# A change to a kernel

A Trainium2 kernel in raw Bass. Each change is traced through the code before it is run; then its result is given, and at the end why.

## The inputs

The reference program's inputs, by name, type and shape:

~~~text
L0_attn_x: float32 [8, 1024, 128]
L0_attn_cos: float32 [256, 128]
L0_attn_sin: float32 [256, 128]
L0_attn_Wq: float32 [128, 1024]
L0_attn_Wk: float32 [128, 3072]
L0_attn_Wv: float32 [128, 3072]
L0_attn_Wb: float32 [128, 24]
L0_attn_Wa: float32 [128, 8]
L0_attn_A_log: float32 [8]
L0_attn_dt_bias: float32 [8]
L0_attn_conv_q: float32 [1024, 4]
L0_attn_conv_k: float32 [3072, 4]
L0_attn_conv_v: float32 [3072, 4]
L0_attn_Wg: float32 [128, 1024]
L0_attn_rms_weight: float32 [128]
L0_attn_Wo: float32 [1024, 128]
L0_ffn_centroids: float32 [8, 128]
L0_ffn_Wp: float32 [128, 128]
L0_ffn_bp: float32 [128]
L0_ffn_W1: float32 [8, 128, 512]
L0_ffn_b1: float32 [8, 512]
L0_ffn_W2: float32 [8, 512, 128]
L0_ffn_b2: float32 [8, 128]
~~~

## The kernel

This version passes the check below. Parts that the changes do not touch are left out, as marked.

~~~python
from contextlib import ExitStack
import concourse.bass as bass
from concourse import mybir
ALU = mybir.AluOpType
ACT = mybir.ActivationFunctionType
AX = mybir.AxisListType
F32 = mybir.dt.float32
F32R = mybir.dt.float32r
P = 128
NB, NT = 8, 1024
NHEAD = 8
NHH = 3
TAPS = 4
HALO = TAPS - 1
CT = 32
R = CT * NHH
LH = 4
NL = NHEAD // LH
NSC = NB * NT // P
CPS = P // CT
NCH = NSC * CPS
TILES = NHEAD * (1 + 2 * NHH)
TPS = TILES // CPS
# ... lines 24 to 35 stand in the diff
EPS_LN = 1e-5
NE, FF = 8, 512
FC = NE * FF // P
FT = 512
FQ = FT // P
MAX_NORM = 0.95
def need(eng, sem, value):
    if isinstance(value, int) and value <= 0:
        return
    eng.wait_ge(sem, value)
def known(value, low, high):
    return not isinstance(value, int) or low <= value < high
def over(ap, shape, axis):
    return ap.unsqueeze(axis).broadcast_to(shape)
# ... lines 50 to 57 left out
def attn_consts():
# ... lines 59 to 62 left out
    after = (k[:, None] > tok[None, :]).astype(np.float32)
# ... lines 64 to 74 left out
    ident = np.eye(P, dtype=np.float32)
# ... lines 76 to 82 left out
C_ID, C_AFTER, C_UPTO, C_EARLY, C_FIRST = 0, P, 2 * P, 3 * P, 4 * P
# ... lines 84 to 88 left out
def attention_part(nc, x, Wq, Wk, Wv, Wb, Wa, A_log, dt_bias, conv_q, conv_k, conv_v, Wg, rms_weight, Wo,
                   consts, x1):
    ctx = ExitStack()
    with ctx:
        def sb(name, shape, dt=F32):
            return ctx.enter_context(nc.sbuf_tensor(name, shape, dt))
# ... lines 95 to 98 left out
        def sems(name, n=NL):
            return [sem(f"{name}{k}") for k in range(n)]
        xf = x.rearrange("b t d -> (b t) d")
        C = sb("C", [P, C_ALL])
        ident = C[:, C_ID:C_ID + P]
        after = C[R:P, C_AFTER:C_AFTER + R]
# ... lines 105 to 112 left out
        WG = sb("WG", [P, NHEAD * P])
# ... lines 114 to 120 left out
        ones = sb("ones", [P, P])
        BETA = sb("BETA", [P, NCH, NHEAD])
        TAIL = sb("TAIL", [P, NCH, NHEAD])
        HEADD = sb("HEADD", [P, NCH, NHEAD])
        WHOLE = sb("WHOLE", [P, NCH, NHEAD])
        G = TAIL
        pctx = ExitStack()
        with pctx:
# ... lines 129 to 136 left out
            Y = psb("Y", [P, NCH, NHEAD])
# ... lines 138 to 151 left out
            with nc.Block() as block:
                @block.sync
                def _(sp):
# ... lines 155 to 167 left out
                    sp.dma_start(WG[:, :], Wg).then_inc(w_in, 16)
# ... lines 169 to 178 left out
                def _(pool):
                    pool.memset(WALL[:, :, :], 0.0).then_inc(wz, 1)
                    pool.memset(ones[:, :], 1.0).then_inc(wz, 1)
# ... lines 182 to 209 left out
                def _(act):
                    act.wait_ge(w_in, 16 * NW)
                    act.activation(AEXP[:, :], AEXP[:, :], ACT.Exp).then_inc(ta, 1)
                    with act.Fori(0, NLOAD // 2) as t:
                        for b in range(2):
                            n = 2 * t + b
                            act.wait_ge(xlt_ps, n + 1)
                            act.activation(XLT[:, b], PXT[:, b], ACT.Copy).then_inc(xlt_sb, 1)
                            act.wait_ge(raw_sb, n + 1)
                            act.activation(BETA[:, bass.ds(n * 16, 16), :], RAW[:, b, :, 0:NHEAD], ACT.Tanh, scale=0.5).then_inc(bt_sb, 1)
                    act.wait_ge(tv, 1)
                    act.activation(flat(U_), flat(U_), ACT.Exp, scale=-1.0).then_inc(ta, 1)
                    for k in range(12):
                        to = (HEADD, TAIL, WHOLE)[k % 3]
                        m = R if k % 3 == 1 else P
                        act.wait_ge(tab_ps, k + 1)
                        act.activation(flat(to)[0:m, 512 * (k // 3):512 * (k // 3) + 512], PTB[0:m, k % 2], ACT.Exp).then_inc(tab_sb, 1)
                @block.vector
                def _(dve):
                    dve.wait_ge(w_in, 16 * NW)
                    def load(t):
                        for b in range(2):
# ... lines 232 to 236 left out
                            dve.tensor_tensor(Y[:, bass.ds(n * 16, 16), :], RAW[:, b, :, NHEAD:2 * NHEAD],
                                              over(DTB[:, :], [P, 16, NHEAD], 1), ALU.add).then_inc(aw_sb, 1)
# ... lines 239 to 245 left out
                    dve.tensor_scalar(z2, u, 2.0, None, ALU.add).then_inc(tv, 1)
# ... lines 247 to 254 left out
                    for s, c in enumerate((13, 11, 9, 7, 5, 3)):
                        dve.wait_ge(tv, 6 + s)
                        dve.scalar_tensor_tensor(g, g, 1.0 / c, z2, ALU.add, ALU.mult).then_inc(tv, 1)
                    dve.wait_ge(tv, 12)
                    dve.scalar_tensor_tensor(g, g, 1.0, z, ALU.add, ALU.mult).then_inc(prep, 1)
                    dve.tensor_scalar(y, y, 0.0, None, ALU.max).then_inc(prep, 1)
                    dve.wait_ge(prep, 2)
                    dve.scalar_tensor_tensor(g, g, 2.0, y, ALU.mult, ALU.add).then_inc(prep, 1)
                    dve.tensor_scalar(AEXP[:, :], AEXP[:, :], -1.0, None, ALU.mult).then_inc(prep, 1)
                    dve.wait_ge(prep, 4)
                    dve.tensor_tensor(G[:, :, :], G[:, :, :], over(AEXP[:, :], [P, NCH, NHEAD], 1), ALU.mult).then_inc(tv, 1)
                    dve.wait_ge(tv, 13)
                    firsts = G[R:R + 1, 0:NCH:NT // CT, :]
                    dve.tensor_scalar(firsts, firsts, -30000.0, None, ALU.add).then_inc(tv, 2)
                    dve.wait_ge(bt_sb, NLOAD)
                    dve.tensor_scalar(flat(BETA), flat(BETA), 1.0, None, ALU.add).then_inc(prep, 1)
                    dve.tensor_scalar(WO[:, :, :], WO[:, :, :], rms[:, 0:1], None, ALU.mult)
                    dve.wait_ge(prep, 5)
                    dve.wait_ge(tab_sb, 12)
                    dve.tensor_scalar(flat(HEADD), flat(HEADD), sign, None, ALU.mult)
                    dve.tensor_tensor(flat(TAIL)[0:R], flat(TAIL)[0:R], flat(BETA)[0:R], ALU.mult).then_inc(prep, 1)
                    dve.wait_ge(prep, 6)
        XR = sb("XR", [P, 2, P])
        XRES = sb("XRES", [P, 2, P])
        XT = sb("XT", [P, 2, HALO + P])
# ... lines 280 to 286 stand in the diff
        R2 = sb("R2", [P, NL, LH])
        S1 = sb("S1", [P, NL, LH])
# ... lines 289 to 295 stand in the diff
        VP = sb("VP", [P, NL, 2, LH, P])
        UM = [sb(f"UM{m}", [R, NL, LH, R], F32R) for m in range(3)]
        Y1, YA, YB, XB, VB = (sb(name, [R, NL, LH, R], F32R) for name in ("Y1", "YA", "YB", "XB", "VB"))
        IDR = sb("IDR", [R, R], F32R)
        YF = sb("YF", [R, NL, LH, R])
        BZ = sb("BZ", [P, NL, LH, P])
        S = sb("S", [P, NHEAD, P])
        GSIL = sb("GSIL", [P, 2, NHEAD, P])
        SSO = sb("SSO", [P, NHEAD])
        FA = sb("FA", [P, NHEAD])
        FB = sb("FB", [P, NHEAD])
        OG = sb("OG", [P, NHEAD, P])
        OGT = sb("OGT", [P, NHEAD, P])
        YL = sb("YL", [P, P])
        ST = sb("ST", [P, 6])
        MV = sb("MV", [P, 2])
        RS = sb("RS", [P, 1])
        X1 = sb("X1", [P, 2, P])
        spare = sb("spare", [P, 1])
        PP = pb("PP", [P, 2, 512])
        PI = pb("PI", [P, NL, 2, 512])
# ... lines 317 to 324 stand in the diff
        READY = 3 + NL * 2 * (1 + LH)
# ... lines 326 to 335 stand in the diff
             "ogt_ps", "ogt_sb"))
        sso_sb, fa_sb, fb_sb, og_sb, wo_ps, y_sb, st_sb, mv_sb, rs_sb, x1_sb = (sem(n) for n in (
            "sso_sb", "fa_sb", "fb_sb", "og_sb", "wo_ps", "y_sb", "st_sb", "mv_sb", "rs_sb", "x1_sb"))
        def all_steps(eng, program):
            for i in range(4):
                for c in range(CPS):
                    program(i, i % 2, c)
            with eng.Fori(2, NSC // 2) as t:
                for half in range(2):
                    for c in range(CPS):
                        program(2 * t + half, half, c)
            for i in range(NSC, NSC + 2):
                for c in range(CPS):
                    program(i, i % 2, c)
        def bufs(k):
            m = level(k)
            return (Y1, YB, YA)[m], (YA, YB, YA)[m], (YB, YA, YB)[m]
        def target(k, group):
            _, t, w = bufs(k)
            return {"XY": XB, "W": w, "Wt": VB, "V": VB, "T": t, "Y": w, "X": XB, "R": VB, "N": YF}[group]
        def tiles(k):
            before = sum(SLOT_TILES[:k])
            return range(before, before + SLOT_TILES[k])
        def lagged(i, half, m):
# ... lines 360 to 362 left out
        with nc.Block() as block:
            @block.sync
            def _(sp):
                def rows(i):
# ... lines 367 to 369 left out
                def program(i, half, c):
                    if c == 0 and known(i + 1, 1, NSC):
                        need(sp, xt_ps, i)
                        sp.dma_start(XR[:, 1 - half], rows((i + 1) % NSC)).then_inc(xr_in[1 - half], 16)
                    if c == 0 and known(i - 2, 0, NSC):
                        need(sp, y_sb, i - 2)
                        sp.dma_start(XRES[:, half], rows(i - 2)).then_inc(xres_in[half], 16)
                    if c == 3 and known(i - 2, 0, NSC):
                        sp.wait_ge(x1_sb, i - 1)
                        sp.dma_start(out_rows(i - 2), X1[:, half]).then_inc(x1_out[half], 16)
                sp.dma_start(XR[:, 0], rows(0)).then_inc(xr_in[0], 16)
                all_steps(sp, program)
                for b in range(2):
                    sp.wait_ge(x1_out[b], 16 * (NSC // 2))
            @block.tensor
            def _(pe):
                def transpose_x(i, half):
                    pe.wait_ge(xr_in[half], 16 * ((i + 2 - half) // 2) if isinstance(i, int) else 8 * (i + 2 - half))
                    pe.transpose(PG[:, 0, 0:P], XR[:, half], ident).then_inc(xt_ps, 1)
                def project(i, half, m):
                    kind, hh, h = tile_of(m)
                    T = TILES * i + m
                    if m == 0:
                        pe.wait_ge(xt_sb, 2 * i + 2)
                    need(pe, taps_sb, 3 * (T - 1))
                    w = {"q": WQ[:, h], "k": WK[:, hh * NHEAD + h], "v": WV[:, hh * NHEAD + h]}[kind]
                    pe.matmul(ptile(m), w, XT[:, half], start=True, stop=True).then_inc(proj_ps, 1)
                def invert(w, par, k, l):
                    need(pe, inva_sb[l], NA * w + groups(k, True))
                    need(pe, invd_sb[l], ND * w + groups(k, False))
                    if k == 0:
                        pe.wait_ge(y1_sb[l], w + 1)
                    if "W" in STAGES[k]:
                        pe.wait_ge((um0_sb, um1_sb, um2_sb)[level(k)][l], w + 1)
                    y, t, wb = bufs(k)
                    for g, group in enumerate(STAGES[k]):
                        for h in range(LH):
                            to = inv(l, g)[:, h]
                            if group == "XY":
                                mm = pe.transpose(to, f32(y, l)[:, h], ident[0:R, 0:R])
                            elif group == "W":
                                mm = pe.matmul(to, UM[level(k)][:, l, h], XB[:, l, h], start=True, stop=True)
                            elif group == "Wt":
                                mm = pe.matmul(to, XB[:, l, h], UM[level(k)][:, l, h], start=True, stop=True)
                            elif group == "V":
                                mm = pe.matmul(to, VB[:, l, h], wb[:, l, h], start=True, stop=True)
                            elif group == "T":
                                mm = pe.matmul(to, wb[:, l, h], y[:, l, h], start=True, stop=True)
                            elif group == "Y":
                                mm = pe.matmul(to, VB[:, l, h], t[:, l, h], start=True, stop=True)
                            elif group == "X":
                                mm = pe.matmul(to, t[:, l, h], VB[:, l, h], start=True, stop=True)
                            elif group == "R":
# ... lines 423 to 430 stand in the diff
                    prep, invn, run = n - 4, n - 5, n - 6
                    sc = (1 - half)
                    rc, rs = (c - 2) % 4, (half if c < 2 else 1 - half)
                    do_prep, do_inv, do_run = (known(w, 0, NCH) for w in (prep, invn, run))
                    do_post = known(i - 2, 0, NSC)
                    here, ahead = known(i, 0, NSC), known(i + 1, 1, NSC)
                    for k in range(NST):
                        for l in range(NL):
                            if do_inv:
                                invert(invn, (c + 1) % 2, k, l)
                            if do_run and k == 0:
                                need(pe, vp_sb[l], run + 2 if not isinstance(run, int) else min(run + 2, NCH))
                                if c == 0:
                                    pe.wait_ge(ex_sb[l], i if not isinstance(i, int) else min(i, NSC))
                                if c == 2 and do_post:
                                    pe.wait_ge((y_sb, ogt_sb[1])[l], i - 1)
                                need(pe, s_sb[l], run)
                                for h in range(LH):
# ... lines 449 to 455 stand in the diff
                                mm.then_inc(z_ps[l], 1)
                            if do_run and k == 2:
                                pe.wait_ge(z_sb[l], run + 1)
                                for h in range(LH):
# ... lines 460 to 513 stand in the diff
                            if c == 3 and k == 10 and here:
                                pe.wait_ge(gm_sb[l], i + 1)
                                if do_prep:
                                    pe.wait_ge(vp_sb[l], prep + 1)
                                else:
                                    pe.wait_ge(gsil_sb[l], i + 1)
                                    if l == 0:
                                        pe.wait_ge(xt_sb, 2 * i + 3)
                                pe.matmul(PG[0:R, l], after, GM[l], start=True, stop=True).then_inc(d_ps[l], 1)
                            if c == 1 and k == 10 and do_post:
                                pe.wait_ge(og_sb, i - 1)
                                if do_prep:
                                    pe.wait_ge(vp_sb[l], prep + 1)
                                else:
                                    pe.wait_ge(s_sb[l], run + 1)
                                for h in range(LH):
                                    mm = pe.transpose(pgh(l)[:, h], OG[:, l * LH + h], ident)
                                mm.then_inc(ogt_ps[l], 1)
                            if c == 1 and k == 11 and l == 1 and do_post:
                                for m in range(NL):
                                    pe.wait_ge(ogt_sb[m], i - 1)
                                for h in range(NHEAD):
                                    mm = pe.matmul(PG[:, 0, 0:P], OGT[:, h], WO[:, h], start=(h == 0), stop=(h == NHEAD - 1))
# ... lines 537 to 543 left out
            def _(act):
                def silu(j, jh, m):
                    T = TILES * j + m
                    kind, hh, h = tile_of(m)
                    act.wait_ge(taps_sb, 3 * (T + 1))
                    if kind != "v":
                        for l in range(NL):
                            need(act, ks_ps[l], CPS * (j - 1))
                    if kind == "v":
                        to = VT[:, jh, h, :, CT * hh:CT * hh + CT]
                    elif kind == "k":
                        to = KQ[:, jh, h, :, CT * hh:CT * hh + CT]
                    else:
                        to = KQ[:, jh, h, :, R:P]
                    act.activation(to, CY[:, m % 4].rearrange("p (c t) -> p c t", c=CPS), ACT.Silu).then_inc(kqv_sb, 1)
                def tap0(i, half, m):
                    T = TILES * i + m
                    kind, hh, h = tile_of(m)
                    cw = {"q": CWQ[:, h], "k": CWK[:, hh * NHEAD + h], "v": CWV[:, hh * NHEAD + h]}[kind]
                    act.wait_ge(proj_ps, T + 1)
                    need(act, kqv_sb, T - 3)
# ... lines 565 to 574 stand in the diff
                    prep, invn, run = n - 4, n - 5, n - 6
                    rc = (c - 2) % 4
                    do_prep, do_inv, do_run = (known(w, 0, NCH) for w in (prep, invn, run))
                    do_post = known(i - 2, 0, NSC)
                    for k in range(NST):
                        for l in range(NL):
                            if do_inv:
                                inv_out(invn, k, l)
                            if l < len(tiles(k)):
                                j, jh, m = lagged(i, half, TPS * c + tiles(k)[l] - 2)
                                if tile_known(j):
                                    silu(j, jh, m)
                            if do_run and k == 1:
                                act.wait_ge(z_ps[l], run + 1)
                                act.activation(BZ[0:R, l], pgh(l, R), ACT.Copy).then_inc(z_sb[l], 1)
                            if do_run and k == 2:
                                act.wait_ge(o_ps[l], run + 1)
                                if c == 2 and do_post:
                                    act.wait_ge(ogt_ps[l], i - 1)
                                rows = slice(CT * rc, CT * rc + CT)
                                act.activation(OG[rows, l * LH:(l + 1) * LH], pgh(l)[rows], ACT.Copy).then_inc(oc_sb[l], 1)
                            if c == 1 and k == 3 and do_post:
                                act.wait_ge(oc_sb[l], run + 1)
                                if l == 0:
                                    need(act, fa_sb, 2 * (i - 2))
                                    need(act, wo_ps, i - 2)
# ... lines 601 to 609 stand in the diff
                                need(act, b_sb[l], prep - 1)
                                for h in range(LH):
                                    op = act.activation(VP[0:R, l, c % 2, h], pgh(l, R)[:, h], ACT.Copy, scale=RT[0:R, l, h:h + 1])
                                op.then_inc(vp_sb[l], 1)
                            if c == 3 and k == 10 and known(i, 0, NSC):
                                act.wait_ge(d_ps[l], i + 1)
                                if do_prep:
                                    for m in range(NL):
                                        act.wait_ge(e2_sb[m], prep + 1)
                                act.activation(EX[:, 2 * l:2 * l + 2].rearrange("p c h t -> p (c h t)"), PG[0:R, l], ACT.Exp).then_inc(ex_sb[l], 1)
                            if c == 1 and k == 10 and do_post:
                                act.wait_ge(ogt_ps[l], i - 1)
                                need(act, wo_ps, i - 2)
                                act.activation(OGT[:, l * LH:(l + 1) * LH], pgh(l), ACT.Copy).then_inc(ogt_sb[l], 1)
                            if l < len(tiles(k)) and tile_known(i):
                                tap0(i, half, TPS * c + tiles(k)[l])
                all_steps(act, program)
            @block.vector
            def _(dve):
                def tap(j, m, s):
                    T = TILES * j + m
                    kind, hh, h = tile_of(m)
                    cw = {"q": CWQ[:, h], "k": CWK[:, hh * NHEAD + h], "v": CWV[:, hh * NHEAD + h]}[kind]
                    dve.wait_ge(tap0_sb, T + 1)
                    need(dve, taps_sb, 3 * T + s - 1)
                    dve.scalar_tensor_tensor(CY[:, m % 4], ptile(m)[:, s:s + P], cw[:, s:s + 1], CY[:, m % 4],
# ... lines 636 to 642 stand in the diff
                        eye = over(ident[0:R, 0:R], [R, LH, R], 1)
                        if group == "V":
# ... lines 645 to 650 stand in the diff
                            op = dve.tensor_copy(to, inv(l, g))
                        op.then_inc(invd_sb[l], 1)
                def program(i, half, c):
                    n = 4 * i + c
                    prep, invn, run = n - 4, n - 5, n - 6
                    do_prep, do_inv, do_run = (known(w, 0, NCH) for w in (prep, invn, run))
                    q = i - 2
                    do_post = known(q, 0, NSC)
                    for k in range(NST):
                        lag = [lagged(i, half, TPS * c + m - 1) for m in tiles(k)]
                        lag = [(j, m) for j, _, m in lag if tile_known(j)]
                        for l in range(NL):
                            if do_inv:
# ... lines 664 to 671 stand in the diff
                                need(dve, s_ps[l], run)
                                for h in range(LH):
# ... lines 674 to 720 stand in the diff
                                dve.tensor_tensor(YL[:, :], PG[:, 0, 0:P], XRES[:, half], ALU.add).then_inc(y_sb, 1)
                            if do_post and c == 2 and l == 0 and k == 1:
                                dve.wait_ge(y_sb, q + 1)
                                dve.bn_stats(ST[:, :], YL[:, :]).then_inc(st_sb, 1)
                                dve.wait_ge(st_sb, q + 1)
                                dve.memset(spare[:, :], 0.0)
                                dve.bn_aggr(MV[:, :], ST[:, :]).then_inc(mv_sb, 1)
                                dve.wait_ge(mv_sb, 2 * q + 1)
                                dve.tensor_scalar(MV[:, 1:2], MV[:, 1:2], EPS_LN, None, ALU.add).then_inc(mv_sb, 1)
                            if do_post and c == 2 and l == 0 and k == 10:
                                dve.wait_ge(rs_sb, q + 1)
                                need(dve, x1_out[half], 8 * (q - half) if not isinstance(q, int) else 16 * (q // 2))
# ... lines 733 to 741 stand in the diff
                    dve.tensor_scalar(XT[:, half, 0:HALO], XT[:, 1 - half, P:], C[:, bass.ds(C_KEEP + i % NSC, 1)],
                                      None, ALU.mult).then_inc(xt_sb, 1)
                dve.memset(XT[:, :, :], 0.0).then_inc(ready, 1)
                dve.memset(S[:, :, :], 0.0).then_inc(ready, 1)
                for l in range(NL):
                    for b in range(2):
                        dve.memset(VP[R:P, l, b], 0.0).then_inc(ready, 1)
                        for h in range(LH):
                            dve.tensor_copy(U[R:P, l, b, h, R:P], ident[R:P, R:P]).then_inc(ready, 1)
                dve.tensor_copy(IDR[:, :], ident[0:R, 0:R]).then_inc(ready, 1)
                dve.wait_ge(ready, READY)
                x_in(0, 0)
                all_steps(dve, program)
            @block.gpsimd
            def _(pool):
                def blocks(w, m, l, par):
                    need(pool, inv_ps[l], NG * (w - 1) + groups(3 * m + 2))
                    return pool.tensor_tensor(UM[m][:, l], U[0:R, l, par, :, 0:R], over(merge[m], [R, LH, R], 1), ALU.mult)
# ... lines 760 to 774 stand in the diff
                        for l in range(NL):
                            blocks(prep - 1, 2, l, (c + 1) % 2).then_inc(um2_sb[l], 1)
                    if do_prep:
                        for l in range(NL):
                            heads = slice(l * LH, (l + 1) * LH)
                            pool.wait_ge(r2_sb[l], prep + 1)
                            pool.tensor_tensor(S1[0:R, l], R2[0:R, l], BETA[0:R, prep, heads], ALU.mult).then_inc(s1_sb[l], 1)
                            need(pool, kd_sb[l], prep)
                            pool.tensor_tensor(KDS[0:R, l], R2[0:R, l], TAIL[0:R, prep, heads], ALU.mult).then_inc(kds_sb[l], 1)
                            pool.wait_ge(ex_sb[c // 2], i)
                            pool.wait_ge(s1_sb[l], prep + 1)
# ... lines 786 to 792 stand in the diff
                                                        over(earlier[:, CT * s:CT * s + CT], [R, LH, CT], 1), ALU.mult)
                            op.then_inc(em_sb[l], 1)
                        for l in range(NL):
                            pool.wait_ge(sse_sb[l], 2 * prep + 1)
                            need(pool, vp_sb[l], prep)
                            pool.tensor_tensor(RT[:, l], SSE[:, l], half4[:, 0:LH], ALU.pow).then_inc(rt_sb[l], 1)
                    if c == 3 and known(i, 0, NSC):
                        for l in range(NL):
                            need(pool, ex_sb[l], i)
                            if do_prep:
                                pool.wait_ge(rt_sb[1], prep + 1)
                                pool.wait_ge(em_sb[1], prep + 1)
                            for b in range(2):
                                op = pool.tensor_tensor(GM[l][:, NHEAD * b:NHEAD * b + NHEAD], over(G[R:P, 4 * i + 2 * l + b], [CT, NHEAD, CT], 2),
                                                        over(upto[:, 0:CT], [CT, NHEAD, CT], 1), ALU.mult)
                            op.then_inc(gm_sb[l], 1)
                            pool.wait_ge(gm_sb[l], i + 1)
                    if c == 1 and do_post:
                        pool.wait_ge(fa_sb, 2 * (i - 1))
                        need(pool, og_sb, i - 2)
                        pool.tensor_tensor(FB[:, :], FA[:, :], mhalf[:, :], ALU.pow).then_inc(fb_sb, 1)
                    if c == 2 and do_post:
                        pool.wait_ge(mv_sb, 2 * (i - 1))
                        need(pool, x1_sb, i - 2)
                        pool.tensor_tensor(RS[:, :], MV[:, 1:2], mhalf[:, 0:1], ALU.pow).then_inc(rs_sb, 1)
                    if do_prep:
                        for l in range(NL):
                            pool.wait_ge(u_sb[l], prep + 1)
                            pool.tensor_tensor(EM[0:R, l, :, 0:R], U[0:R, l, c % 2, :, 0:R], over(first, [R, LH, R], 1), ALU.mult).then_inc(seed_sb[l], 1)
                            pool.wait_ge(seed_sb[l], prep + 1)
                            need(pool, invd_sb[l], ND * (prep - 1) + groups(3, False))
                            pool.tensor_tensor(Y1[:, l], EM[0:R, l, :, 0:R], over(ident[0:R, 0:R], [R, LH, R], 1), ALU.add).then_inc(y1_sb[l], 1)
                            blocks(prep, 0, l, c % 2).then_inc(um0_sb[l], 1)
                all_steps(pool, program)
def ffn_part(nc, x1, cent, Wp, bp, W1, b1, W2, b2, consts, out):
    ctx = ExitStack()
    with ctx:
        def sb(name, shape):
            return ctx.enter_context(nc.sbuf_tensor(name, shape, F32))
# ... lines 832 to 837 left out
        C = sb("Cf", [P, C_ALL])
        ident = C[:, C_ID:C_ID + P]
# ... lines 840 to 889 left out
        with nc.Block() as block:
# ... lines 891 to 921 left out
            def _(pe):
# ... lines 923 to 925 left out
                pe.transpose(PC[:, 0:NE], CEN[:, :], ident[0:NE, 0:NE]).then_inc(cen_ps, 1)
# ... lines 927 to 942 left out
                def step(t, b):
# ... lines 944 to 948 left out
                    pe.wait_ge(xt_sb, u + 1)
# ... lines 950 to 977 left out
            def _(act):
                act.wait_ge(w_in, 16 * NWF)
                act.activation(CSQ[:, :], CEN[:, :], ACT.Square, accum_out=cs[:, 0:1]).then_inc(cen, 1)
# ... lines 981 to 985 left out
                def step(t, b):
# ... lines 987 to 990 left out
                    act.activation(XH2[:, :], PR[:, :], ACT.Square, bias=BP[:, 0:1]).then_inc(xh2_sb, 1)
# ... lines 992 to 1017 left out
            def _(dve):
# ... lines 1019 to 1033 left out
                dve.tensor_scalar(CNS[:, 1], CNS[:, 0], -1.0, 1.0, ALU.mult, ALU.add).then_inc(rt, ROUTE - 2)
# ... lines 1035 to 1041 left out
                def step(t, b):
                    u = 2 * t + b
                    dve.wait_ge(xt_ps, u + 1)
                    dve.tensor_copy(XIT[:, b], PT[:, :]).then_inc(xt_sb, 1)
# ... lines 1046 to 1049 left out
                    dve.tensor_tensor(ACC[:, b].rearrange("p q d -> p (q d)"), PC[:, :], XI[:, b].rearrange("p q d -> p (q d)"),
                                      ALU.add).then_inc(acc_sb, 1)
# ... lines 1052 to 1063 left out
                    dve.tensor_scalar(VE[:, :], MV[:, :, 1], EPS_LN, None, ALU.add).then_inc(ln, 1)
# ... lines 1065 to 1152 left out
~~~

## The check

Each version is built for the chip and then run in the instruction-level simulator with its race detector on. The run must end, and the outputs must be finite and agree with the reference within bounds. A version can fail by a data race, a semaphore race, a deadlock, NaN or inf, wrong values, a read of memory that it has not written, or a refusal by the build. The simulator fills memory that was never written with NaN and refuses most reads of bytes that still belong to an earlier tile.

## Change 1, to the kernel above

~~~diff
--- before.py
+++ after.py
@@ -24,12 +24,13 @@
 STAGES = [("XY",)] + 3 * [("W", "Wt"), ("V", "T"), ("Y", "X")] + [("R",), ("N",)]
 NST = len(STAGES)
 NG = sum(len(s) for s in STAGES)
-ON_ACT = ("XY", "W", "Wt", "X", "N")
 SLOT_TILES = [1] * 10 + [2, 2]
 def level(k):
     return min(max(k - 1, 0) // 3, 2)
+def on_act(k, group):
+    return group in ("XY", "W", "Wt", "X") or (k, group) == (3, "Y")
 def groups(k, act=None):
-    return sum(act is None or (g in ON_ACT) == act for s in STAGES[:k] for g in s)
+    return sum(act is None or on_act(j, g) == act for j in range(k) for g in STAGES[j])
 NA, ND = groups(NST, True), groups(NST, False)
 EPS_L2 = 1e-6
 EPS_RMS = 1e-5
@@ -280,7 +281,8 @@
         KQ = sb("KQ", [P, 2, NHEAD, CPS, P])
         VT = sb("VT", [P, 2, NHEAD, CPS, R])
         CY = sb("CY", [P, 4, P])
-        SQ = sb("SQ", [P, NL, LH, P])
+        EM = sb("EM", [P, NL, LH, P])
+        SSQ = sb("SSQ", [P, NL, LH])
         SSE = sb("SSE", [P, NL, LH])
         QSE = sb("QSE", [P, 2, NHEAD])
         RT = sb("RT", [P, NL, LH])
@@ -289,7 +291,6 @@
         KDS = sb("KDS", [P, NL, LH])
         EX = sb("EX", [R, CPS, NHEAD, CT])
         E2 = sb("E2", [R, NL, LH, CT])
-        EM = SQ
         U = sb("U", [P, NL, 2, LH, P])
         KD = sb("KD", [P, NL, 2, LH, P])
         GM = [KD[R:P, l, 0].rearrange("p h (a t) -> p (h a) t", t=CT) for l in range(NL)]
@@ -317,8 +318,6 @@
         PG = pb("PG", [P, NL, 512])
         pgh = lambda l, m=P: PG[0:m, l].rearrange("p (h c) -> p h c", h=LH)
         inv = lambda l, g: PI[0:R, l, g, 0:LH * R].rearrange("p (h c) -> p h c", h=LH)
-        PSS = [PG[:, l, 0:LH] for l in range(NL)]
-        PSQ = [PG[:, l, LH:2 * LH] for l in range(NL)]
         f32 = lambda t, l: t[:, l].bitcast(F32)
         ptile = lambda m: PP[:, m % 2, 0:HALO + P]
         ready = sem("ready")
@@ -326,10 +325,10 @@
         xr_in, xres_in, x1_out = sems("xr_in", 2), sems("xres_in", 2), sems("x1_out", 2)
         xt_ps, xt_sb, proj_ps, tap0_sb, taps_sb, kqv_sb = (sem(n) for n in (
             "xt_ps", "xt_sb", "proj_ps", "tap0_sb", "taps_sb", "kqv_sb"))
-        (sq_sb, ss_ps, gm_sb, d_ps, ex_sb, sse_sb, r2_sb, rt_sb, s1_sb, kds_sb, e2_sb, em_sb, seed_sb, y1_sb,
+        (ssq_sb, gm_sb, d_ps, ex_sb, sse_sb, r2_sb, rt_sb, s1_sb, kds_sb, e2_sb, em_sb, seed_sb, y1_sb,
          kk_ps, u_sb, kr_ps, kd_sb, vr_ps, vp_sb, ks_ps, b_sb, z_ps, z_sb, o_ps, oc_sb, s_ps, s_sb,
          inv_ps, inva_sb, invd_sb, gate_ps, um0_sb, um1_sb, um2_sb, gsil_sb, ogt_ps, ogt_sb) = (sems(n) for n in (
-             "sq_sb", "ss_ps", "gm_sb", "d_ps", "ex_sb", "sse_sb", "r2_sb", "rt_sb", "s1_sb", "kds_sb", "e2_sb",
+             "ssq_sb", "gm_sb", "d_ps", "ex_sb", "sse_sb", "r2_sb", "rt_sb", "s1_sb", "kds_sb", "e2_sb",
              "em_sb", "seed_sb", "y1_sb", "kk_ps", "u_sb", "kr_ps", "kd_sb", "vr_ps", "vp_sb", "ks_ps", "b_sb",
              "z_ps", "z_sb", "o_ps", "oc_sb", "s_ps", "s_sb", "inv_ps", "inva_sb", "invd_sb", "gate_ps",
              "um0_sb", "um1_sb", "um2_sb", "gsil_sb",
@@ -423,8 +422,7 @@
                                 pe.matmul(to, IDR[:, :], XB[:, l, h], start=True, stop=False)
                                 mm = pe.matmul(to, U[0:R, l, par, h, 0:R], f32(XB, l)[:, h], start=False, stop=True)
                             else:
-                                pe.matmul(to, IDR[:, :], YB[:, l, h], start=True, stop=False)
-                                mm = pe.matmul(to, VB[:, l, h], YB[:, l, h], start=False, stop=True)
+                                mm = pe.matmul(to, VB[:, l, h], YB[:, l, h], start=True, stop=True)
                         mm.then_inc(inv_ps[l], 1)
                 def program(i, half, c):
                     n = 4 * i + c
@@ -449,7 +447,7 @@
                                     mm = pe.matmul(pgh(l)[:, h], KQ[:, rs, l * LH + h, rc], S[:, l * LH + h], start=True, stop=True)
                                 mm.then_inc(ks_ps[l], 1)
                             if do_run and k == 1:
-                                pe.wait_ge(inva_sb[l], NA * (run + 1))
+                                pe.wait_ge(invd_sb[l], ND * (run + 1))
                                 pe.wait_ge(b_sb[l], run + 1)
                                 for h in range(LH):
                                     mm = pe.matmul(pgh(l, R)[:, h], YF[:, l, h], BZ[0:R, l, h], start=True, stop=True)
@@ -460,54 +458,46 @@
                                     mm = pe.matmul(pgh(l)[CT * rc:CT * rc + CT, h], U[:, l, c % 2, h, R:P], BZ[:, l, h],
                                                    start=True, stop=True)
                                 mm.then_inc(o_ps[l], 1)
-                            if do_prep and k == 3:
+                            if do_run and k == 3:
+                                pe.wait_ge(oc_sb[l], run + 1)
+                                for h in range(LH):
+                                    mm = pe.matmul(pgh(l)[:, h], KD[0:R, l, c % 2, h], BZ[0:R, l, h], start=True, stop=True)
+                                mm.then_inc(s_ps[l], 1)
+                            if do_prep and k == 4:
                                 if do_run:
-                                    pe.wait_ge(oc_sb[l], run + 1)
+                                    pe.wait_ge(s_sb[l], run + 1)
                                 else:
                                     need(pe, vp_sb[l], prep)
                                     if c == 0:
                                         pe.wait_ge(ex_sb[l], i)
-                                pe.wait_ge(sq_sb[l], prep + 1)
-                                for h in range(LH):
-                                    pe.matmul(PSS[l][:, h:h + 1], SQ[:, l, h], ones[:, 0:1], start=True, stop=True)
-                                    mm = pe.matmul(PSQ[l][CT * c:CT * c + CT, h:h + 1], SQ[:, l, h, R:P], ones[:, 0:1], start=True, stop=True)
-                                mm.then_inc(ss_ps[l], 1)
-                            if do_run and k == 4:
+                                pe.wait_ge(kqv_sb, TILES * i)
+                                for h in range(LH):
+                                    mm = pe.transpose(pgh(l)[:, h], KQ[:, sc, l * LH + h, c], ident)
+                                mm.then_inc(kr_ps[l], 1)
+                            if c == 3 and k == 6 and here:
                                 if do_prep:
-                                    pe.wait_ge(sse_sb[l], 2 * prep + 2)
+                                    pe.wait_ge(kd_sb[l], prep + 1)
+                                elif do_run:
+                                    pe.wait_ge(s_sb[l], run + 1)
+                                pe.matmul(PG[:, l], XT[:, half, HALO:], WG[:, l * 512:(l + 1) * 512], start=True, stop=True).then_inc(gate_ps[l], 1)
+                            if c == 3 and k == 8 and l == 0 and ahead:
+                                if do_prep:
+                                    pe.wait_ge(u_sb[0], prep + 1)
                                 else:
-                                    pe.wait_ge(oc_sb[l], run + 1)
-                                for h in range(LH):
-                                    mm = pe.matmul(pgh(l)[:, h], KD[0:R, l, c % 2, h], BZ[0:R, l, h], start=True, stop=True)
-                                mm.then_inc(s_ps[l], 1)
-                            if c == 3 and k == 5 and here:
-                                if do_run:
-                                    pe.wait_ge(s_sb[l], run + 1)
-                                elif do_prep:
-                                    pe.wait_ge(sse_sb[l], 2 * prep + 2)
-                                pe.matmul(PG[:, l], XT[:, half, HALO:], WG[:, l * 512:(l + 1) * 512], start=True, stop=True).then_inc(gate_ps[l], 1)
-                            if c == 3 and k == 6 and l == 0 and ahead:
-                                pe.wait_ge(gsil_sb[0], i + 1)
+                                    pe.wait_ge(gsil_sb[0], i + 1)
                                 transpose_x(i + 1, 1 - half)
                             if do_prep and k == 7:
-                                pe.wait_ge(sse_sb[l], 2 * prep + 2)
-                                if do_run:
-                                    pe.wait_ge(s_sb[l], run + 1)
+                                pe.wait_ge(kd_sb[l], prep + 1)
                                 if c == 3 and here:
                                     pe.wait_ge(gsil_sb[l], i + 1)
-                                if c == 3 and l == 0 and ahead:
-                                    pe.wait_ge(xt_sb, 2 * i + 3)
                                 for h in range(LH):
                                     kq = KQ[:, sc, l * LH + h, c]
                                     mm = pe.matmul(pgh(l, R)[:, h], kq[:, 0:R], kq, start=True, stop=True)
                                 mm.then_inc(kk_ps[l], 1)
-                            if do_prep and k == 8:
+                            if do_prep and k == 9:
                                 pe.wait_ge(u_sb[l], prep + 1)
-                                for h in range(LH):
-                                    mm = pe.transpose(pgh(l, R)[:, h], KQ[:, sc, l * LH + h, c, 0:R], ident)
-                                mm.then_inc(kr_ps[l], 1)
-                            if do_prep and k == 9:
-                                pe.wait_ge(kd_sb[l], prep + 1)
+                                if c == 3 and l == 0 and ahead:
+                                    pe.wait_ge(xt_sb, 2 * i + 3)
                                 for h in range(LH):
                                     mm = pe.transpose(pgh(l, R)[:, h], VT[:, sc, l * LH + h, c], ident)
                                 mm.then_inc(vr_ps[l], 1)
@@ -565,10 +555,8 @@
                     act.activation(CY[:, m % 4], ptile(m)[:, 0:P], ACT.Copy, scale=cw[:, 0:1]).then_inc(tap0_sb, 1)
                 def inv_out(w, k, l):
                     for g, group in enumerate(STAGES[k]):
-                        if group in ON_ACT:
+                        if on_act(k, group):
                             act.wait_ge(inv_ps[l], NG * w + groups(k) + g + 1)
-                            if group == "N":
-                                need(act, z_ps[l], w)
                             act.activation(target(k, group)[:, l], inv(l, g), ACT.Copy).then_inc(inva_sb[l], 1)
                 def program(i, half, c):
                     n = 4 * i + c
@@ -601,9 +589,22 @@
                                 for h in range(l * LH, (l + 1) * LH):
                                     op = act.activation(OGT[:, h], OG[:, h], ACT.Square, accum_out=SSO[:, h:h + 1])
                                 op.then_inc(sso_sb, 1)
-                            if c == 3 and k == 5 and known(i, 0, NSC):
+                            if do_prep and k == 4:
+                                act.wait_ge(kr_ps[l], prep + 1)
+                                need(act, y1_sb[l], prep)
+                                need(act, sse_sb[l], 2 * prep)
+                                for h in range(LH):
+                                    op = act.activation(EM[:, l, h], pgh(l)[:, h], ACT.Square, accum_out=SSQ[:, l, h:h + 1])
+                                op.then_inc(ssq_sb[l], 1)
+                            if c == 3 and k == 6 and known(i, 0, NSC):
                                 act.wait_ge(gate_ps[l], i + 1)
                                 act.activation(GSIL[:, half, l * LH:(l + 1) * LH], pgh(l), ACT.Silu).then_inc(gsil_sb[l], 1)
+                            if do_prep and k == 5:
+                                act.wait_ge(kds_sb[l], prep + 1)
+                                need(act, s_ps[l], prep - 1)
+                                for h in range(LH):
+                                    op = act.activation(KD[0:R, l, c % 2, h], pgh(l, R)[:, h], ACT.Copy, scale=KDS[0:R, l, h:h + 1])
+                                op.then_inc(kd_sb[l], 1)
                             if do_prep and k == 9:
                                 act.wait_ge(vr_ps[l], prep + 1)
                                 act.wait_ge(rt_sb[l], prep + 1)
@@ -636,7 +637,7 @@
                                              ALU.mult, ALU.add).then_inc(taps_sb, 1)
                 def inv_out(w, k, l):
                     for g, group in enumerate(STAGES[k]):
-                        if group in ON_ACT:
+                        if on_act(k, group):
                             continue
                         dve.wait_ge(inv_ps[l], NG * w + groups(k) + g + 1)
                         to = target(k, group)[:, l]
@@ -645,6 +646,9 @@
                             op = dve.tensor_tensor(to, inv(l, g), eye, ALU.add)
                         elif group == "T":
                             op = dve.tensor_tensor(to, f32(bufs(k)[0], l), inv(l, g), ALU.add)
+                        elif group == "N":
+                            need(dve, z_ps[l], w)
+                            op = dve.tensor_tensor(to, f32(YB, l), inv(l, g), ALU.add)
                         elif group == "R":
                             op = dve.scalar_tensor_tensor(to, inv(l, g), -1.0, eye, ALU.mult, ALU.add)
                         else:
@@ -664,8 +668,10 @@
                                 inv_out(invn, k, l)
                             if lag and l == 0:
                                 tap(*lag[0], 1)
-                            if lag and l == 1:
+                            if len(lag) == 1 and l == 1:
                                 tap(*lag[0], 3)
+                            if len(lag) == 2 and l == 1:
+                                tap(*lag[1], 1)
                             if do_run and k == 0:
                                 dve.wait_ge(ks_ps[l], run + 1)
                                 dve.wait_ge(vp_sb[l], run + 1)
@@ -674,47 +680,42 @@
                                     op = dve.scalar_tensor_tensor(BZ[:, l, h], pgh(l)[:, h], HEADD[:, run, l * LH + h:l * LH + h + 1],
                                                                   VP[:, l, c % 2, h], ALU.mult, ALU.add)
                                 op.then_inc(b_sb[l], 1)
-                            if do_prep and k == 3:
-                                dve.wait_ge(ss_ps[l], prep + 1)
+                            if do_prep and k == 4:
+                                dve.wait_ge(ssq_sb[l], prep + 1)
                                 need(dve, rt_sb[l], prep)
-                                dve.tensor_scalar(SSE[:, l], PSS[l], EPS_L2, None, ALU.add).then_inc(sse_sb[l], 1)
+                                dve.tensor_scalar(SSE[:, l], SSQ[:, l], EPS_L2, None, ALU.add).then_inc(sse_sb[l], 1)
                                 rows = slice(CT * c, CT * c + CT)
-                                dve.tensor_scalar(QSE[rows, 1 - half, l * LH:(l + 1) * LH], PSQ[l][rows], EPS_L2, None, ALU.add).then_inc(sse_sb[l], 1)
+                                dve.tensor_scalar(QSE[rows, 1 - half, l * LH:(l + 1) * LH], SSQ[R:P, l], EPS_L2, None, ALU.add).then_inc(sse_sb[l], 1)
                                 dve.wait_ge(sse_sb[l], 2 * prep + 1)
                                 need(dve, kds_sb[l], prep)
                                 dve.reciprocal(R2[0:R, l], SSE[0:R, l]).then_inc(r2_sb[l], 1)
-                            if do_run and k == 4:
+                            if do_run and k == 3:
                                 dve.wait_ge(s_ps[l], run + 1)
                                 for h in range(LH):
                                     hd = l * LH + h
                                     op = dve.scalar_tensor_tensor(S[:, hd], S[:, hd], WHOLE[:, run, hd:hd + 1], pgh(l)[:, h],
                                                                   ALU.mult, ALU.add)
                                 op.then_inc(s_sb[l], 1)
-                            if c == 3 and k == 6 and l == 0 and known(i + 1, 1, NSC):
+                            if c == 3 and k == 8 and l == 0 and known(i + 1, 1, NSC):
                                 x_in(i + 1, 1 - half)
+                            if do_post and c == 1 and k == 7:
+                                dve.wait_ge(fb_sb, q + 1)
+                                dve.wait_ge(gsil_sb[1], q + 1)
+                                for h in range(l * LH, (l + 1) * LH):
+                                    op = dve.scalar_tensor_tensor(OG[:, h], OG[:, h], FB[:, h:h + 1], GSIL[:, half, h], ALU.mult, ALU.mult)
+                                if l == 1:
+                                    op.then_inc(og_sb, 1)
                             if do_prep and k == 7:
                                 dve.wait_ge(kk_ps[l], prep + 1)
                                 dve.wait_ge(em_sb[l], prep + 1)
                                 need(dve, o_ps[l], prep - 1)
                                 dve.tensor_tensor(U[0:R, l, c % 2], pgh(l, R), EM[0:R, l], ALU.mult).then_inc(u_sb[l], 1)
-                            if do_prep and k == 8:
-                                dve.wait_ge(kr_ps[l], prep + 1)
-                                dve.wait_ge(kds_sb[l], prep + 1)
-                                need(dve, s_ps[l], prep - 1)
-                                dve.tensor_tensor(KD[0:R, l, c % 2], pgh(l, R), over(KDS[0:R, l], [R, LH, P], 2), ALU.mult).then_inc(kd_sb[l], 1)
                             if do_post and c == 1 and k == 5 and l == 0:
                                 dve.wait_ge(sso_sb, 2 * q + 2)
                                 need(dve, fb_sb, q)
                                 dve.tensor_scalar(FA[:, :], QSE[:, half], EPS_RMS * P, None, ALU.mult).then_inc(fa_sb, 1)
                                 dve.wait_ge(fa_sb, 2 * q + 1)
                                 dve.scalar_tensor_tensor(FA[:, :], SSO[:, :], 1.0 / P, FA[:, :], ALU.mult, ALU.add).then_inc(fa_sb, 1)
-                            if do_post and c == 1 and k == 9:
-                                dve.wait_ge(fb_sb, q + 1)
-                                dve.wait_ge(gsil_sb[1], q + 1)
-                                for h in range(l * LH, (l + 1) * LH):
-                                    op = dve.scalar_tensor_tensor(OG[:, h], OG[:, h], FB[:, h:h + 1], GSIL[:, half, h], ALU.mult, ALU.mult)
-                                if l == 1:
-                                    op.then_inc(og_sb, 1)
                             if do_post and c == 1 and k == 11 and l == 1:
                                 dve.wait_ge(wo_ps, q + 1)
                                 dve.wait_ge(xres_in[half], 8 * (q + 2 - half) if not isinstance(q, int) else 16 * ((q + 2) // 2))
@@ -733,9 +734,10 @@
                                 dve.tensor_scalar(X1[:, half], YL[:, :], MV[:, 0:1], RS[:, 0:1], ALU.subtract, ALU.mult).then_inc(x1_sb, 1)
                             if lag and l == 0:
                                 tap(*lag[0], 2)
-                        if len(lag) > 1:
-                            for s in (1, 2, 3):
-                                tap(*lag[1], s)
+                            if len(lag) == 2:
+                                if l == 1:
+                                    tap(*lag[1], 2)
+                                tap(*lag[l], 3)
                 def x_in(i, half):
                     dve.wait_ge(xt_ps, i + 1)
                     dve.tensor_copy(XT[:, half, HALO:], PG[:, 0, 0:P]).then_inc(xt_sb, 1)
@@ -760,15 +762,7 @@
                 def program(i, half, c):
                     n = 4 * i + c
                     prep = n - 4
-                    sc = 1 - half
                     do_prep, do_post = known(prep, 0, NCH), known(i - 2, 0, NSC)
-                    if do_prep:
-                        for l in range(NL):
-                            heads = slice(l * LH, (l + 1) * LH)
-                            pool.wait_ge(kqv_sb, TILES * i)
-                            need(pool, y1_sb[l], prep)
-                            kq = KQ[:, sc, heads, c]
-                            pool.tensor_tensor(SQ[:, l], kq, kq, ALU.mult).then_inc(sq_sb[l], 1)
                     if known(prep - 1, 0, NCH):
                         for l in range(NL):
                             blocks(prep - 1, 1, l, (c + 1) % 2).then_inc(um1_sb[l], 1)
@@ -786,7 +780,7 @@
                             need(pool, em_sb[l], prep)
                             pool.tensor_tensor(E2[:, l], EX[:, c, heads], over(S1[0:R, l], [R, LH, CT], 2), ALU.mult).then_inc(e2_sb[l], 1)
                             pool.wait_ge(e2_sb[l], prep + 1)
-                            pool.wait_ge(ss_ps[l], prep + 1)
+                            pool.wait_ge(ssq_sb[l], prep + 1)
                             need(pool, u_sb[l], prep)
                             for s in range(P // CT):
                                 op = pool.tensor_tensor(EM[0:R, l, :, CT * s:CT * s + CT], E2[:, l],
~~~

### Trace

1. Hunks in order.
   - `on_act(k, group)` replaces `ON_ACT`: "N" moves to Vector, "Y" of stage 3 moves to Scalar.
   - `SQ` becomes `EM` under its own name; `SSQ [P, NL, LH]` is added (32 bytes a partition). The alias and `PSS`/`PSQ` go.
   - Semaphores `sq_sb`, `ss_ps` go; `ssq_sb` comes.
   - PE: N is one matmul; z waits on `invd_sb`; s moves to k=3; `kr` becomes a full 128-wide transpose at k=4; gate moves to k=6, x transpose to k=8; kk stays at 7; vr stays at 9 with new waits.
   - ACT: Square with `accum_out` at k=4, KD at k=5, gate Silu at k=6.
   - DVE: N add, SSE/QSE from `SSQ`, s at k=3, x_in at k=8, OG at k=7, taps reordered.
   - Pool: SQ product removed, EM waits on `ssq_sb`.

2. Group counts. Stages hold 1 + 18 + 2 = 21 groups. ACT: XY 1, W 3, Wt 3, X 3, Y 1 = 11. DVE: V 3, T 3, Y 2, R, N = 10. The old split was 11 and 10 too. `groups(3, False)` is still 2 (V, T of k=2), so Pool's wait before `Y1` keeps its meaning.

3. Y of stage 3 on ACT. Level is 0, so `w` = YB. Its readers before the overwrite are the k=2 matmuls; ACT waits for `inv_ps` of k=3, issued later on PE, and the Trainium skill's TensorE page says matmuls complete in program order. The next reader is PE at k=4, after `need(pe, inva_sb[l], NA * w + groups(k, True))`. DVE's in-place T at k=5 follows through `inv_ps`. Closed.

4. N. Is YB the final Y? `bufs` at m=2 gives y=YA, t=YA, w=YB, so stage 9 leaves Y in YB. The old result was YB + VBᵀ·YB; the new one takes the product in PSUM and adds `f32(YB, l)`. Equal values. YF's old readers: `need(dve, z_ps[l], w)`; with w = n-5 this is run+1, the current z. PE's z waits `invd_sb >= ND*(run+1)`, and N is the last DVE group. YB is next overwritten by ACT at W of the next w, behind PE's k=0 wait on `ND * w`. The PI bank is held by the same wait.

5. PG bank l through a step: ks, z, o, s, kr, (gate), kk, (x), vr, (d or ogt), (wo).
   - s at k=3 waits `oc_sb` run+1. kr waits `s_sb` run+1, read out by DVE.
   - Without run (n=4, 5): n=4 waits `ex_sb >= 1` at c=0, n=5 waits `vp_sb >= 1`.
   - Gate at c=3 waits `kd_sb` prep+1. Does that cover the Square reads? KD waits `kds_sb`, from Pool after `r2_sb`, from DVE after `ssq_sb`. Yes.
   - kk waits `kd_sb` and, at c=3, `gsil_sb`. The x transpose waits `u_sb[0]`, or `gsil_sb[0]` at i=0. vr waits `u_sb` and for l=0 `xt_sb >= 2*i+3`, the PG copy of x_in(i+1).
   - At i=65, c=0 and 1, only run is live: s is read by `s_sb`, on which ogt waits.
   No two engines meet in a bank.

6. `kr` content. `KQ[:, sc, h, c]` is features by 96 k tokens and 32 q tokens, so the transpose has k norms on partitions 0–95 and q norms on 96–127. Four heads of 128 fp32 fill 512 columns, exactly one bank. `accum_out` sums along the free dimension, which is the feature sum. Input readiness: `pe.wait_ge(kqv_sb, TILES * i)`; ACT issues the last two silus of i-1 at k=0 and 1 of c=0, before its k=4. No cycle.

7. EM and SSQ reuse. ACT's Square overwrites `EM[:, l]` after `y1_sb >= prep`: Pool's seed and Y1 reads of prep-1 are done, and the U read lies before them through `u_sb`. Pool rewrites EM after `ssq_sb >= prep+1`. `SSQ` is overwritten after `sse_sb >= 2*prep`, both DVE reads. Every partition of SSQ is written before `SSE[:, l]` is formed, so RT sees no unwritten byte.

8. QSE. Input starts at partition 96, output at 32c, both 32 partitions by 4. Is the shift a hang form? The VectorE page's hang clause needs two SBUF tensor inputs in different quadrants; this has one, and its model lets input and output quadrants differ. The q sum for chunk c belongs in rows 32c, as PSQ had it. Closed.

9. KD on ACT. Scale `KDS[0:R, l, h:h+1]` is a per-partition operand, legal, and equals the old product. Slot c%2 was read by the s matmul of prep-2: `need(act, s_ps[l], prep - 1)`. PE's s reads chunk run = prep-2; its `kd_sb` wait was made at k=7 two steps before. KDS rewrite: Pool's `need(pool, kd_sb[l], prep)`. GM occupies partitions 96–127 only.

10. Deadlock over Pool. ACT k=5, l=0 needs `kds_sb[0]`; Pool needs `r2_sb[0]`, from DVE k=4, from ACT k=4. For l=1 Pool first finishes EM of l=0: `ssq_sb[0]`, `ex_sb`, old `u_sb`. All earlier work. PE k=4 needs `um1_sb`, which Pool issues first in the step.

11. OG at c=1, k=7. DVE waits `fb_sb`; Pool's FB needs `fa_sb` from DVE k=5 and, before it, R2, EM and RT of this step, all supplied by k=4 work. Pool's seed wait on `u_sb` comes after FB, so DVE's later U write is not needed first. PE reads OG at k=10 behind `og_sb`.

12. Taps. One lag tile: tap 1 and 2 at l=0, 3 at l=1. Two: l=0 gives lag[0] taps 1, 2, 3; l=1 gives lag[1] taps 1, 2, 3. The count 3T+s-1 stays in order. At k=10, tap(10, 1) now waits inside l=1 for tap0(10), which ACT issues at l=0. At k=11, tap(12, 1) needs tap0(12) and projection 12, which needs tile 10 complete: done at k=10, l=1. Silu(11) at l=1 needs tile 11, done at l=0. The line placing `project` is left out; its old slot works with tap0 unchanged.

13. x_in at k=8. XT's other half was read by work of i-1, earlier on PE than the transpose whose `xt_ps` DVE awaits. The first project of i+1 waits `xt_sb 2*i+4`, a step later. OG is read with `GSIL[:, half]` at c=1; the gate at c=3 rewrites it after PE's `og_sb` wait.

14. Weighing. No step leaves a fault. SBUF grows by 32 bytes a partition before padding. The riskiest new access is ACT's Square output into `EM`, shared with Pool and DVE; `need(act, y1_sb[l], prep)` closes one side and `pool.wait_ge(ssq_sb[l], prep + 1)` the other. The forecast is that the version passes.

Verdict before the run: it passes the check (chance of passing: 87 in 100).

### Result

The version passed the check.

## Why change 1 passed

A near version deadlocked:

~~~text
DeadlockException: Deadlock detected!
simulate(): machine quiescent with 30 timeline(s) still parked — deadlock:
  core 0 I-10157: parked on SemWait { wait: SyncWait { sync_type: semaphore, id: 178, ant_name: Some("s_ps0"), wait_mode: sem_ge_imm, wait_value: Some(1), wait_reg: None }, receive_overhead_ns: 8 }
  core 0 I-1079: parked on SemWait { wait: SyncWait { sync_type: semaphore, id: 160, ant_name: Some("kd_sb0"), wait_mode: sem_ge_imm, wait_value: Some(3), wait_reg: None }, receive_overhead_ns: 29 }
[cut]
~~~

From that version to this one (the hunks that bear on the fault; 6 others are left out):

~~~diff
--- before.py
+++ after.py
@@ -458,7 +459,12 @@
                                                    start=True, stop=True)
                                 mm.then_inc(o_ps[l], 1)
-                            if do_prep and k == 3:
+                            if do_run and k == 3:
+                                pe.wait_ge(oc_sb[l], run + 1)
+                                for h in range(LH):
+                                    mm = pe.matmul(pgh(l)[:, h], KD[0:R, l, c % 2, h], BZ[0:R, l, h], start=True, stop=True)
+                                mm.then_inc(s_ps[l], 1)
+                            if do_prep and k == 4:
                                 if do_run:
-                                    pe.wait_ge(oc_sb[l], run + 1)
+                                    pe.wait_ge(s_sb[l], run + 1)
                                 else:
                                     need(pe, vp_sb[l], prep)
@@ -469,17 +475,9 @@
                                     mm = pe.transpose(pgh(l)[:, h], KQ[:, sc, l * LH + h, c], ident)
                                 mm.then_inc(kr_ps[l], 1)
-                            if do_run and k == 5:
+                            if c == 3 and k == 6 and here:
                                 if do_prep:
                                     pe.wait_ge(kd_sb[l], prep + 1)
-                                else:
-                                    pe.wait_ge(oc_sb[l], run + 1)
-                                for h in range(LH):
-                                    mm = pe.matmul(pgh(l)[:, h], KD[0:R, l, c % 2, h], BZ[0:R, l, h], start=True, stop=True)
-                                mm.then_inc(s_ps[l], 1)
-                            if c == 3 and k == 6 and here:
-                                if do_run:
+                                elif do_run:
                                     pe.wait_ge(s_sb[l], run + 1)
-                                elif do_prep:
-                                    pe.wait_ge(kd_sb[l], prep + 1)
                                 pe.matmul(PG[:, l], XT[:, half, HALO:], WG[:, l * 512:(l + 1) * 512], start=True, stop=True).then_inc(gate_ps[l], 1)
                             if c == 3 and k == 8 and l == 0 and ahead:
@@ -604,5 +600,5 @@
                                 act.wait_ge(gate_ps[l], i + 1)
                                 act.activation(GSIL[:, half, l * LH:(l + 1) * LH], pgh(l), ACT.Silu).then_inc(gsil_sb[l], 1)
-                            if do_prep and k == 4:
+                            if do_prep and k == 5:
                                 act.wait_ge(kds_sb[l], prep + 1)
                                 need(act, s_ps[l], prep - 1)
@@ -694,5 +690,5 @@
                                 need(dve, kds_sb[l], prep)
                                 dve.reciprocal(R2[0:R, l], SSE[0:R, l]).then_inc(r2_sb[l], 1)
-                            if do_run and k == 5:
+                            if do_run and k == 3:
                                 dve.wait_ge(s_ps[l], run + 1)
                                 for h in range(LH):
~~~

The weak place is the pair of waits between `KD` and the state matmul. ACT writes `KD[0:R, l, c % 2, h]` after `need(act, s_ps[l], prep - 1)`. With `prep = n-4` and `run = n-6`, `prep - 1` equals `run + 1`, so ACT awaits the state matmul of the same step.

In this version PE issues that matmul at k=3 behind `pe.wait_ge(oc_sb[l], run + 1)` alone. The transpose feeding `KD` comes later, at k=4, and ACT writes `KD` at k=5. PE's waits on `kd_sb[l]` at `prep + 1` follow at k=6 and k=7, so no cycle forms.

The near version issued the state matmul at k=5 after `pe.wait_ge(kd_sb[l], prep + 1)`. ACT could raise that count only after `s_ps[l]` reached `run + 1`.

The message shows both sides: `s_ps0` wanted at 1 and `kd_sb0` at 3. They fit prep=2, run=0, the first step with both live. Likely the first parked instruction is ACT's and the second PE's, since the message prints no engine.

The deciding rule comes from the code: a matmul must not wait for a buffer write that itself waits for that matmul. The slot's reuse stays protected, because `KD` of prep still waits for the reader of prep-2.

On a chip. No chip run of this version is shown, and a pass in the simulator leaves that open.

The trace in hindsight. The forecast was right. Step 9 decided it: it matched `need(act, s_ps[l], prep - 1)` to "chunk run = prep-2" and placed PE's `kd_sb` wait two steps earlier. Step 5 gave the other half, "s at k=3 waits `oc_sb` run+1". Neither wrote out the possible cycle, and step 10 tested Pool's chain instead.

Step 5 is false in "At i=65, c=0 and 1, only run is live". With NCH = 256, n=260 gives invn=255, so the inversion is live at c=0, and `do_post` holds for i-2=63 at both. Its ordering conclusion stands.

Step 3 is false in "The next reader is PE at k=4". Stage 4 holds only W and Wt, which read `XB` and `UM[level(k)]`. With `bufs` at m=1 giving y=YB, PE first reads the new YB in T of k=5. PE's `inva_sb` wait at k=4 comes before that too, so the ordering holds.

Step 12 rested on the left-out place of `project`. The pass settles the doubts over tap order and Pool's chain in the simulator.

To carry over. When a matmul and the write of its double-buffered operand are moved between stages, reduce both waits to the same step index and check that the matmul is issued without waiting for the write that awaits it.
